# A change to a kernel

A Trainium2 kernel in Tile. Each change is traced through the code before it is run; then its result is given, and at the end why.

## The reference

~~~python
import numpy as np
import jax
import jax.numpy as jnp
def _softmax(x, axis=-1):
    return jax.nn.softmax(x, axis=axis)
def _gelu(x):
    return jax.nn.gelu(x, approximate=True)
def _silu(x):
    return jax.nn.silu(x)
def _sigmoid(x):
    return jax.nn.sigmoid(x)
def _layernorm(x, axis=-1, eps=1e-05):
    m = jnp.mean(x, axis=axis, keepdims=True)
    v = jnp.var(x, axis=axis, keepdims=True)
    return (x - m) / jnp.sqrt(v + eps)
def _scatter_add(tgt, idx, src, axis=0):
    return tgt.at[idx].add(src)
def _segment_sum(src, seg, n):
    return jax.ops.segment_sum(src, seg, n)
kernel_name = 'mk_gnn_preln_d2_gnn_r8_c01074'
def setup_inputs(seed: int=0):
    np.random.seed(seed)
    _w = jnp.asarray
    def _rec_inputs():
        import jax
        import jax.numpy as jnp
        _gk = jax.random.key(seed)
        x = -0.0005121 + 1.001 * jax.random.normal(jax.random.fold_in(_gk, 1), (12500, 64), jnp.float32)
        _s = jax.random.randint(jax.random.fold_in(_gk, 2), (100000,), 0, 12500, jnp.int32)
        _d = jax.random.randint(jax.random.fold_in(_gk, 3), (100000,), 0, 12500, jnp.int32)
        _loop = jnp.arange(12500, dtype=jnp.int32)
        src = jnp.concatenate([_s, _d, _loop])
        dst = jnp.concatenate([_d, _s, _loop])
        _o = jnp.argsort(dst, stable=True)
        src = src[_o]
        dst = dst[_o]
        edge_attr_8 = 0.000398945 + 1.00003 * jax.random.normal(jax.random.fold_in(_gk, 12), (212500, 8), jnp.float32)
        edge_type_16 = jax.random.randint(jax.random.fold_in(_gk, 14), (212500,), 0, 16, jnp.int32)
        return (x, src, dst, edge_attr_8, edge_type_16)
    x, src, dst, edge_attr_8, edge_type_16 = _rec_inputs()
    def _L0_gnn_setup():
        import jax, jax.numpy as jnp
        import numpy as np
        N_NODES = 6250
        N_EDGES = 100000
        D_IN = 64
        D_OUT = 64
        NUM_RELS = 16
        key = jax.random.key(seed)
        k1, k2, k3, k4, k5 = jax.random.split(key, 5)
        feat = jax.random.normal(k1, (N_NODES, D_IN), dtype=jnp.float32)
        weight = jax.random.normal(k2, (NUM_RELS, D_IN, D_OUT), dtype=jnp.float32) * 0.05
        src = jax.random.randint(k3, (N_EDGES,), 0, N_NODES, dtype=jnp.int32)
        dst = jax.random.randint(k4, (N_EDGES,), 0, N_NODES, dtype=jnp.int32)
        etypes = jax.random.randint(k5, (N_EDGES,), 0, NUM_RELS, dtype=jnp.int32)
        return {'feat': feat, 'weight': weight, 'src': src, 'dst': dst, 'etypes': etypes}
    _L0_gnn_all = _L0_gnn_setup()
    _L0_gnn_in = {k: v for k, v in _L0_gnn_all.items() if k in ('weight',)}
    del _L0_gnn_all
    def _L1_gnn_setup():
        import jax, jax.numpy as jnp
        import numpy as np
        N_NODES = 6250
        E_EDGES = 100000
        IN_F = 64
        OUT_F = 64
        EDGE_F = 8
        key = jax.random.key(seed)
        ks = jax.random.split(key, 6)
        x = jax.random.normal(ks[0], (N_NODES, IN_F), dtype=jnp.float32)
        edge_index = jax.random.randint(ks[1], (2, E_EDGES), 0, N_NODES, dtype=jnp.int64)
        edge_attr = jax.random.normal(ks[2], (E_EDGES, EDGE_F), dtype=jnp.float32)
        fan_in1 = 2 * IN_F + EDGE_F
        W1 = jax.random.normal(ks[3], (fan_in1, OUT_F), dtype=jnp.float32) / np.sqrt(fan_in1)
        b1 = jnp.zeros((OUT_F,), dtype=jnp.float32)
        W2 = jax.random.normal(ks[4], (OUT_F, OUT_F), dtype=jnp.float32) / np.sqrt(OUT_F)
        b2 = jnp.zeros((OUT_F,), dtype=jnp.float32)
        return {'x': x, 'edge_index': edge_index, 'edge_attr': edge_attr, 'W1': W1, 'b1': b1, 'W2': W2, 'b2': b2}
    _L1_gnn_all = _L1_gnn_setup()
    _L1_gnn_in = {k: v for k, v in _L1_gnn_all.items() if k in ('W1', 'b1', 'W2', 'b2')}
    del _L1_gnn_all
    return {'x': x, 'src': src, 'dst': dst, 'edge_attr_8': edge_attr_8, 'edge_type_16': edge_type_16, 'L0_gnn_weight': _L0_gnn_in['weight'], 'L1_gnn_W1': _L1_gnn_in['W1'], 'L1_gnn_b1': _L1_gnn_in['b1'], 'L1_gnn_W2': _L1_gnn_in['W2'], 'L1_gnn_b2': _L1_gnn_in['b2']}
def reference(x, src, dst, edge_attr_8, edge_type_16, L0_gnn_weight, L1_gnn_W1, L1_gnn_b1, L1_gnn_W2, L1_gnn_b2):
    import jax
    import jax.numpy as jnp
    def _L0_gnn_ref(feat, weight, src, dst, etypes):
        import jax, jax.numpy as jnp
        import numpy as np
        N_NODES = 6250
        N_EDGES = 100000
        D_IN = 64
        D_OUT = 64
        NUM_RELS = 16
        num_rels = weight.shape[0]
        h_src = feat[src]
        msg = jnp.zeros((h_src.shape[0], weight.shape[2]), dtype=feat.dtype)
        for r in range(num_rels):
            mask = etypes == r
            msg = msg + h_src * mask[:, None].astype(feat.dtype) @ weight[r]
        out = jax.ops.segment_sum(msg, dst, num_segments=feat.shape[0])
        return out
    def _L1_gnn_ref(x, edge_index, edge_attr, W1, b1, W2, b2):
        import jax, jax.numpy as jnp
        import numpy as np
        N_NODES = 6250
        E_EDGES = 100000
        IN_F = 64
        OUT_F = 64
        EDGE_F = 8
        src, dst = (edge_index[0], edge_index[1])
        msg_input = jnp.concatenate([x[src], x[dst], edge_attr], axis=1)
        h = jax.nn.relu(msg_input @ W1 + b1)
        msg = h @ W2 + b2
        out = jax.ops.segment_sum(msg, dst, num_segments=x.shape[0])
        return out
    edge_index = jnp.stack([src, dst])
    h = jnp.maximum(_layernorm(x, axis=-1), 0.0)
    x = x + _L0_gnn_ref(h, L0_gnn_weight, src, dst, edge_type_16)
    h = jnp.maximum(_layernorm(x, axis=-1), 0.0)
    x = x + _L1_gnn_ref(h, edge_index, edge_attr_8, L1_gnn_W1, L1_gnn_b1, L1_gnn_W2, L1_gnn_b2)
    return x
_drawn_inputs = setup_inputs
def setup_inputs(seed=0):
    import zlib
    import numpy as np
    out = dict(_drawn_inputs(seed))
    spreads = {'L1_gnn_b1': (0.0, 0.1), 'L1_gnn_b2': (0.0, 0.1)}
    factors = {}
    for name, (base, spread) in spreads.items():
        noise = np.random.default_rng([zlib.crc32(name.encode()), seed]).standard_normal(out[name].shape)
        drawn = base * np.exp(spread * noise) if base else spread * noise
        out[name] = jnp.asarray(drawn.astype(out[name].dtype))
    for name, factor in factors.items():
        out[name] = (out[name] * factor).astype(out[name].dtype)
    return out
~~~

## The kernel

This version passes the check below. Parts that the changes do not touch are left out, as marked.

~~~python
from contextlib import ExitStack, contextmanager
import numpy as np
import concourse.bacc as bacc
import concourse.bass as bass
import concourse.tile as tile
from concourse import mybir
from concourse._compat import with_exitstack
from concourse.bass_utils import run_bass_kernel_spmd
from concourse.masks import make_identity, make_upper_triangular
F32 = mybir.dt.float32
BF16 = mybir.dt.bfloat16
I32 = mybir.dt.int32
AF = mybir.ActivationFunctionType
ALU = mybir.AluOpType
AX = mybir.AxisListType
# ... lines 16 to 18 left out
P = 128
N = 12500
D = 64
R = 16
EA = 8
E = 212500
EPS = 1e-5
NB = -(-N // P)
LB = 14
# ... lines 28 to 32 left out
NT = 1664
EP = NT * P
PAD_DST = N
DA = D + 1
G = 4
W = 40
WT = 12
RW = R * WT
RH = R // 2
HW = RH * WT
AHEAD = 128
AHEAD2 = AHEAD + 28
NGR = NT // G
NTR = -(-E // P)
NTC = -(-(E - N) // P)
NGC = -(-NTC // G)
ROW = 208
# ... lines 50 to 55 stand in the diff
LROW = 416
LWIN = 672
LN = 32
LPARTS = EP // (P * LROW)
LOOPS_UPTO = [0, 2560, 5632, 8704, NB * P]
SRC = 1 << 14
MOVE = 1 << 19
# ... lines 63 to 73 stand in the diff
GS2 = 17
SLACK = 2
SN = BS * P
NFIN = NB // BS + 1
BLOCKS = [(BS * k, BS) for k in range(NFIN - 2)] + [(NB - 2, 1), (NB - 1, 1)]
# ... lines 79 to 92 stand in the diff
            most.append((x + ahead, ahead))
# ... lines 94 to 99 stand in the diff
        least.append((q * P * LROW, LOOPS_UPTO[q]))
# ... lines 101 to 107 stand in the diff
NG = NT // P
SB = 8
NS = -(-((EP + NB * (P - 1)) // P) // SB) * SB
NSB = NS // SB
CH = 17
assert NSB % CH == 0
JT = -(-NS // P)
REC = 4 + EA
def bc(ap, axis, n, shape):
# ... lines 117 to 123 stand in the diff
    keep = ctx.enter_context(tc.tile_pool(name="keep", bufs=1))
    dram = ctx.enter_context(tc.tile_pool(name="dram", bufs=1, space=DRAM))
    h_rows = dram.tile([NB * P, D], F32, name="h_rows")
    a_rows = dram.tile([NB * P, D], F32, name="a_rows")
    b_rows = dram.tile([NW, D], F32, name="b_rows")
    dst_l = dram.tile([NGR, G * P], BF16, name="dst_l")
    edges_c = dram.tile([EC * 2, 1], I32, name="edges_c")
    t_loop = dram.tile([NB * P, 1], F32, name="t_loop")
# ... lines 132 to 134 left out
    G_.iota(iota_n, pattern=[[1, P]], base=0, channel_multiplier=0, allow_small_or_imprecise_dtypes=True)
    eps = keep.tile([P, 1], F32, name="eps")
    V.memset(eps, EPS)
    x_sb = keep.tile([P, NB * D], F32, name="x_sb")
    x3 = x_sb.rearrange("p (b d) -> p b d", d=D)
    tail = N - (NB - 1) * P
    def load_x(b0, Q):
        full = min(b0 + LB, NB - 1)
        Q.dma_start(x3[:, b0:full, :], x[b0 * P : full * P].rearrange("(b p) d -> p b d", p=P))
        if b0 + LB == NB:
# ... lines 145 to 151 stand in the diff
    iota_s = keep.tile([P, RW], F32, name="iota_s")
    G_.iota(iota_s, pattern=[[1, RW]], base=0, channel_multiplier=0, allow_small_or_imprecise_dtypes=True)
    neg_w = keep.tile([W, 1], F32, name="neg_w")
    G_.iota(neg_w, pattern=[[0, 1]], base=0, channel_multiplier=-1, allow_small_or_imprecise_dtypes=True)
    def stats(pool, x_b, nb, name):
        st = pool.tile([P, nb, 6], F32, name=f"{name}_st")
        mv = pool.tile([P, nb, 2], F32, name=f"{name}_mv")
        rs = pool.tile([P, 2, nb], F32, name=f"{name}_rs")
        for k in range(nb):
            V.bn_stats(st[:, k, :], x_b[:, k, :])
        for k in range(nb):
            V.bn_aggr(mv[:, k, :], st[:, k, :])
        S.activation(rs[:, 0, :], mv[:, :, 1], AF.Sqrt, bias=eps, scale=1.0)
        V.reciprocal(rs[:, 1, :], rs[:, 0, :])
        return mv, rs[:, 1, :]
    def layer_norm(pool, b0, nb, name):
        shape = [P, nb, D]
        mv, rs = stats(pool, x3[:, b0 : b0 + nb, :], nb, name)
        h = pool.tile(shape, F32, name=f"{name}_h")
        V.tensor_tensor(h, x3[:, b0 : b0 + nb, :], bc(mv[:, :, 0], 2, D, shape), op=ALU.subtract)
        V.scalar_tensor_tensor(h, h, 0.0, bc(rs, 2, D, shape), op0=ALU.max, op1=ALU.mult)
# ... lines 173 to 186 left out
    def front(pool, xf):
        for k, nb in enumerate(FRONT):
            j0 = sum(FRONT[:k])
            x_b = xf[:, j0 : j0 + nb, :]
            mv, rs = stats(pool, x_b, nb, "r")
            off = pool.tile([P, nb], F32, name="r_off")
            last = V.scalar_tensor_tensor(off, mv[:, :, 0], -1.0, rs, op0=ALU.mult, op1=ALU.mult)
# ... lines 194 to 203 left out
    def in_order():
        with ExitStack() as c2:
            own = c2.enter_context(tc.tile_pool(name="own", bufs=1))
            land = c2.enter_context(tc.tile_pool(name="land", bufs=14))
            c3 = c2.enter_context(ExitStack())
            prep = c3.enter_context(tc.tile_pool(name="prep", bufs=2))
# ... lines 210 to 225 left out
            V_, S_, T_, Q_, P_ = (InOrder(e) for e in (V, S, T, nc.sync, G_))
            def load_rows(c, Q):
                firsts = first_of(rows_c[c], Q)
                w = prep.tile([P, 3, WIN + 1], I32, name="c_in")
                Q.dma_start(w, rows_c[c])
                return w, firsts
            def first_of(rows, Q):
                d = prep.tile([P // 2, 2], I32, name="r_first")
                Q.dma_start(d, rows[:, 0, :1].rearrange("(h p) o -> p (h o)", h=2))
# ... lines 235 to 240 stand in the diff
            src_c = own.tile([P, UPTO[-1]], I32, name="src_c")
            rsel = own.tile([P, RH], F32, name="rsel")
            G_.iota(rsel, pattern=[[2, RH]], base=0, channel_multiplier=0, allow_small_or_imprecise_dtypes=True)
            V.tensor_single_scalar(rsel[D:], rsel[D:], 1.0, op=ALU.add)
            place_c = own.tile([P // 2, PARTS, 2], F32, name="place_c")
            G_.iota(
                place_c,
                pattern=[[P * ROW, PARTS], [ROW, 2]],
                base=0,
                channel_multiplier=2 * ROW,
                allow_small_or_imprecise_dtypes=True,
# ... lines 252 to 276 stand in the diff
            for t in hid:
# ... lines 278 to 284 stand in the diff
            def weights_of_attributes():
                for t in b_win:
                    Q_.dma_start(t[W:, :], w1[2 * D :])
                    yield
            def local_targets():
                n = NGR // RB
                d = prep.tile([n, RB, G * P], I32, name="local_d", bufs=1)
                f = prep.tile([n, RB], I32, name="local_f", bufs=1)
                o = prep.tile([n, RB, G * P], BF16, name="local_o", bufs=1)
                Q_.dma_start(d, dst[:EP].rearrange("(n g e) -> n g e", n=n, g=RB))
                Q_.dma_start(f, first.rearrange("(n g) -> n g", n=n))
                yield from rest(8)
                for g in range(RB):
                    V_.tensor_tensor(o[:, g, :], d[:, g, :], f[:, g : g + 1].to_broadcast([n, G * P]), op=ALU.subtract)
                    yield
                Q_.dma_start(dst_l.rearrange("(n g) e -> n g e", n=n), o)
                Q_.dma_start(src_i, src_t)
# ... lines 302 to 323 left out
            def compact(c, rows, V, rest):
                d0 = prep.tile([P, 1], F32, name="c_d0")
                few = prep.tile([P, 1], F32, name="c_few")
                rows, firsts = rows
                at = prep.tile([P // 2, 2], F32, name="c_at")
                to = prep.tile([P // 2, 2], I32, name="c_to")
                f = prep.tile([P, 3, WIN + 1], F32, name="c_f", bufs=1)
                v = prep.tile([P, WIN], I32, name="c_v", bufs=1)
                move = prep.tile([P, WIN], I32, name="c_move", bufs=1)
                w = prep.tile([P, CL, 2], I32, name="c_out")
                dst_w, src_w, typ_w = rows[:, 0, :], rows[:, 1, :WIN], rows[:, 2, :WIN]
                past, m, word = f[:, 0, :], f[:, 1, :WIN], f[:, 2, :WIN]
                V.tensor_copy(d0, dst_w[:, :1])
                V.tensor_scalar(past, dst_w, d0, None, op0=ALU.subtract)
                yield
                V.tensor_tensor(m, past[:, 1:], past[:, :WIN], op=ALU.is_equal)
                V.tensor_tensor(m, m, past[:, :WIN], op=ALU.mult)
                yield
                V.tensor_scalar(word, typ_w, 1.0, 0.0, op0=ALU.add, op1=ALU.max)
                V.tensor_scalar(word, word, float(R + 1), float(SRC), op0=ALU.min, op1=ALU.mult)
                yield
                V.tensor_tensor(word, word, src_w, op=ALU.add)
                V.scalar_tensor_tensor(v, m, float(MOVE), word, op0=ALU.mult, op1=ALU.add)
                yield
                V.tensor_single_scalar(next(odds_of), past[:, WIN - 1 : WIN], float(WIN - 1 - CL), op=ALU.is_gt)
                V.tensor_single_scalar(few, past[:, ROW : ROW + 1], float(ROW - CL), op=ALU.is_lt)
                V.scalar_tensor_tensor(
                    next(odds_of), dst_w[:, ROW : ROW + 1], float(N), few, op0=ALU.is_lt, op1=ALU.mult
                )
                V.tensor_tensor(at, place_c[:, c, :], firsts, op=ALU.subtract)
                V.tensor_scalar(at, at, 0.0, float(EC - CL), op0=ALU.max, op1=ALU.min)
                V.tensor_single_scalar(to, at, 2.0, op=ALU.mult)
                yield
                for k in range(5):
                    n = 1 << k
                    V.tensor_single_scalar(move, v, MOVE << k, op=ALU.bitwise_and)
                    V.copy_predicated(v[:, : WIN - n], move[:, n:], v[:, n:])
                    yield
                V.tensor_single_scalar(w[:, :, 0], v[:, :CL], MOVE - 1, op=ALU.bitwise_and)
                V.tensor_single_scalar(move[:, :CL], v[:, :CL], 19, op=ALU.logical_shift_right)
                yield
                V.tensor_scalar(w[:, :, 1], move[:, :CL], d0, None, op0=ALU.add)
                yield from rest(8)
                yield from store(edges_c, to, w.rearrange("p c k -> p (c k)"), rest)
            def store(table, to, rows, rest, pause=16):
                for half in range(2):
                    P_.indirect_dma_start(
                        out=table[:, :],
                        out_offset=bass.IndirectOffsetOnAxis(ap=to[:, half : half + 1], axis=0),
                        in_=rows[half * P // 2 : (half + 1) * P // 2],
# ... lines 374 to 379 stand in the diff
                return w, first_of(rows_l[q], Q_)
            def loops(q, rows, pauses=(8, 16)):
                d0 = prep.tile([P, 1], F32, name="l_d0")
                few = prep.tile([P, 1], F32, name="l_few")
                rows, firsts = rows
                to = prep.tile([P // 2, 2], I32, name="l_to")
                f = prep.tile([P, 4, LWIN + 1], F32, name="l_f", bufs=1)
                top = prep.tile([P, LN], F32, name="l_top")
                top_i = prep.tile([P, LN], I32, name="l_top_i")
# ... lines 389 to 391 left out
                V_.tensor_scalar(past, dst_w, d0, None, op0=ALU.subtract)
                yield
                V_.tensor_tensor(ends, past[:, 1:], past[:, :LWIN], op=ALU.subtract)
                yield
                V_.tensor_scalar(typ, typ_w, 1.0, 0.0, op0=ALU.add, op1=ALU.max)
# ... lines 397 to 432 left out
            def load_tiles(c, Q):
                b0, b1 = UPTO[c], UPTO[c + 1]
                n = b1 - b0
                q = prep.tile([PMAX // 2, 2, P, 2], I32, name="t_in")
                row = prep.tile([1, 2, PMAX], I32, name="t_row")
                words = edges_c[2 * P * b0 : 2 * P * b1, :]
                Q.dma_start(q[: n // 2], words.rearrange("(r i e w) o -> r i e (w o)", i=2, e=P, w=2))
                Q.dma_start(row[:, 0, :n], words.rearrange("(t x) o -> o t x", x=2 * P)[:, :, 1])
                Q.dma_start(row[:, 1, :n], step_c[b0:b1].unsqueeze(0))
                return q, row
            def codes(c, q, row, psA, V, S, T, rest):
                b0, nt = UPTO[c], UPTO[c + 1] - UPTO[c]
                n = nt // 2
                i_ = prep.tile([PMAX // 2, 3, 2, P], I32, name="t_i", bufs=1)
                f = prep.tile([PMAX // 2, 3, 2, P], F32, name="t_f", bufs=1)
                most = prep.tile([PMAX // 2, 1], F32, name="t_most")
                code = prep.tile([P, PMAX], F32, name="code")
# ... lines 450 to 455 stand in the diff
                V.tensor_single_scalar(rel, word, 14, op=ALU.logical_shift_right)
                yield
                V.tensor_single_scalar(sf, low, float(N - 1), op=ALU.min)
                V.tensor_single_scalar(even, rel, 1, op=ALU.bitwise_and)
                yield
                V.tensor_tensor(d, q[:n, :, :, 1], bc(first_d, 2, P, [n, 2, P]), op=ALU.subtract)
                V.tensor_tensor(most[:n], d[:, 0, P - 1 :], d[:, 1, P - 1 :], op=ALU.max)
                V.tensor_single_scalar(next(odds_of)[:n], most[:n], float(WT), op=ALU.is_ge)
                yield
                V.scalar_tensor_tensor(d, rel, float(WT // 2), d, op0=ALU.mult, op1=ALU.add)
                V.scalar_tensor_tensor(d, even, -float(HW - WT // 2), d, op0=ALU.mult, op1=ALU.add)
                yield
# ... lines 468 to 473 stand in the diff
                V.tensor_tensor(places[:, :nt], row[:, 0, :nt], row[:, 1, :nt], op=ALU.subtract)
                V.tensor_scalar(
                    places[:, :nt], places[:, :nt], 0.0, float(SN + AHEAD - WT), op0=ALU.max, op1=ALU.min
                )
                yield from rest(2)
                yield from take(bank)
                turned = psA.tile([P, 2, 2, PMAX // 2], F32, name="hT", bufs=1)
                for k, t in enumerate((sf, d)):
# ... lines 482 to 485 left out
                V.tensor_copy(src_c[:, b0 : b0 + nt].rearrange("p (r i) -> p i r", i=2), turned[:, 0, :, :n])
# ... lines 487 to 494 left out
            def gather(table, idx, g, last):
                t = land.tile([P, G, D], F32, name="rows")
                tiles = [i for i in range(G) if g * G + i < last]
                for i in tiles:
                    k = g * G + i
                    P_.indirect_dma_start(
                        out=t[:, i, :],
                        out_offset=None,
                        in_=table,
                        in_offset=bass.IndirectOffsetOnAxis(ap=idx[:, k : k + 1], axis=0),
                    )
                return t, len(tiles)
            def relations(code, k, n):
                off = wk.tile([P, G, RW], BF16, name="off_r")
                oh = wk.tile([P, G, RW], F32, name="oh_r", bufs=L1_PE[0] + 2)
                for i in range(n):
                    S_.activation(off[:, i, :], iota_s, AF.Abs, bias=code[:, k + i : k + i + 1])
                S_.activation(oh[:, :n, :], off[:, :n, :], AF.Relu, bias=1.0, scale=-1.0)
                return oh
            def windows(row, k, top, engine, n=RG):
                with behind(engine.engine):
                    _, vals = nc.values_load_multi_w_load_instructions(
                        row[0:1, k : k + n],
                        engines=(engine.engine.engine,),
                        min_val=0,
                        max_val=top,
                        skip_runtime_bounds_check_because="no less than 0, and no more than the last place",
                    )
                return vals
# ... lines 524 to 526 left out
            def finish(k, psA):
# ... lines 528 to 547 left out
                st = wk.tile([P, nb, 6], F32, name="s_st")
                mv = wk.tile([P, nb, 2], F32, name="s_mv")
                rs = wk.tile([P, 2, nb], F32, name="s_rs")
# ... lines 551 to 589 left out
            codes_of = {}
# ... lines 591 to 594 left out
            def some(t, at, b0, n, psA):
# ... lines 596 to 600 left out
                rel = prep.tile([P, BS * P], F32, name="b_rel", bufs=3)
# ... lines 602 to 628 left out
            def verdict(psA):
                span = prep.tile([NGR // G, 2, G], I32, name="v_span", bufs=1)
                bad = prep.tile([NGR // G, G], F32, name="v_bad", bufs=1)
# ... lines 632 to 641 left out
                V_.scalar_tensor_tensor(
                    bad, span[:, 1, :], -float(W), span[:, 0, :], op0=ALU.add, op1=ALU.is_ge,
                    accum_out=next(odds_of)[: NGR // G],
                )
                for k, (n, op) in enumerate(((len(LEAST), ALU.is_lt), (len(MOST), ALU.is_gt))):
                    V_.scalar_tensor_tensor(
                        bad_l[:, :n], lim[:, k, 0, :n], 0.0, lim[:, k, 1, :n], op0=ALU.add, op1=op,
                        accum_out=next(odds_of)[:1],
# ... lines 650 to 659 left out
            def chain(*parts):
                for part in parts:
                    yield from part
            def prepare(c, psA):
                rows = load_rows(c, Q_)
                yield from rest(6)
                yield from compact(c, rows, V_, rest)
                yield from rest(16)
                q, row = load_tiles(c, Q_)
                yield from rest(10)
                yield from codes(c, q, row, psA, V_, S_, T_, rest)
            def more_loops(q):
                rows = load_loops(q)
# ... lines 673 to 678 stand in the diff
                    yield from more_loops(c // 2 + 1)
                if c == 1:
                    yield from local_targets()
                    yield from weights_of_attributes()
                yield from locals_of(c)
                if c + 1 == PARTS:
                    yield from verdict(psA)
            def first_layer(psA, loops_0):
                first_loops = loops(0, loops_0, (12, 4))
                for _ in range(16):
                    next(first_loops)
# ... lines 690 to 701 stand in the diff
                            pa_of[g][half * D : (half + 1) * D, i, :],
                            lhsT=rows_of[g][:, i, :],
                            rhs=oh_of[g][:, i, half * HW : (half + 1) * HW],
                            start=True,
                            stop=True,
                        )
# ... lines 708 to 740 stand in the diff
                                next(part)
                        if it == BEGIN - 1:
                            for _ in chain(*first_begin):
                                pass
                    now, adds = of_pe.get(it, []), of_add.get(it, [])
                    for g in now:
                        pa_of[g] = psA.tile([P, G, HW], F32, name="pa", bufs=4)
                    for j in range(max(len(now), len(adds))):
                        for i in range(G):
                            if j < len(now) and i < n_of[now[j]]:
# ... lines 751 to 754 left out
                            add(a, i)
                            for _ in range(1 if a <= FIN1[NREG - 1] else 2 if a <= FIN1[NFIN - 2] else 3):
                                next(open_step, None)
                            next(fresh, None)
# ... lines 759 to 794 left out
            def second_layer(ps):
# ... lines 796 to 798 left out
                a_of, n_of, oh_of, pz_of, hid_of, pa_of = {}, {}, {}, {}, {}, {}
                at, at_b = {}, {}
                of_z, of_hid, of_pe, of_add = (turns(lag, NGR) for lag in (L2_Z, L2_HID, L2_PE, L2_ADD))
                for it in range(NGR + L2_ADD[1]):
# ... lines 803 to 834 left out
                    for g in of_hid.get(it, []):
                        n = n_of[g]
                        if n:
# ... lines 838 to 840 left out
                            oh_of[g] = wk2.tile([P, G, W], F32, name="oh", bufs=5)
# ... lines 842 to 856 left out
                    next(open_step, None)
                    for g in of_add.get(it, []):
                        if n_of[g]:
                            if g % RG == 0:
                                at.update(enumerate(windows(place_row, g, SN + AHEAD2 - W, V_), g))
                            to = sums[STEP[g] % 2][:, bass.ds(at.pop(g), W)]
                            V_.tensor_tensor(to, to, pa_of.pop(g), op=ALU.add)
                        if g in FIN:
                            k = FIN.index(g)
                            for _ in open_step:
                                pass
                            if k + 1 < NFIN:
                                n = BLOCKS[k][1] * P
                                V_.tensor_copy(sums[(k + 1) % 2][:, :AHEAD2], sums[k % 2][:, n : n + AHEAD2])
                            open_step = results(k, ps)
                for _ in open_step:
                    pass
            with tc.tile_pool(name="own_ps1", bufs=1, space=PSUM) as psA:
# ... lines 875 to 882 stand in the diff
                for _ in codes(0, q, row, psA, V, S, T, lambda n: ()):
                    pass
                loops_0 = load_loops(0)
                for last_front in h_of:
                    pass
                last_ins[V] = last_front
                c4.close()
                wk = c3.enter_context(tc.tile_pool(name="first_wk", bufs=2))
                first_layer(psA, loops_0)
            c3.close()
            wk2 = c2.enter_context(tc.tile_pool(name="second_wk", bufs=2))
            last_ins.clear()
            with tc.tile_pool(name="own_ps2", bufs=1, space=PSUM) as psB:
                second_layer(psB)
    def in_any_order():
        for b0 in range(0, NB, XB):
            load_x(b0, nc.sync)
        with ExitStack() as c0:
# ... lines 901 to 905 left out
            early = c0.enter_context(tc.tile_pool(name="early", bufs=1))
            blk_row = early.tile([1, 2, P * JT], I32, name="blk_row")
            with ExitStack() as c1:
                big = c1.enter_context(tc.tile_pool(name="p1big", bufs=1))
                wk = c1.enter_context(tc.tile_pool(name="p1wk", bufs=2))
# ... lines 911 to 921 left out
                wrel = big.tile([D, R, D], F32, name="wrel")
# ... lines 923 to 936 left out
                ok = big.tile([P, NT], F32, name="ok")
# ... lines 938 to 952 left out
                OB = 16
# ... lines 954 to 1001 left out
                LB = 14
# ... lines 1003 to 1025 left out
                CB = 13
                n_batches = NT // OB
                for q in range(n_batches):
                    t0 = q * OB
                    if q % CB == 0:
                        cs = slice(t0, t0 + CB * OB)
                        at = wk.tile([P, CB * OB, EA], F32, name="at")
# ... lines 1033 to 1105 left out
            def gather(pool, table, rc, j0, col):
                t = pool.tile([P, SB, D], F32, name="rows_of", bufs=4)
                for i in range(SB):
                    G_.indirect_dma_start(
                        out=t[:, i, :],
                        out_offset=None,
                        in_=table,
                        in_offset=bass.IndirectOffsetOnAxis(ap=rc[:, j0 + i, col : col + 1], axis=0),
                    )
                return t
            def block_offsets(sb, k, engine):
                w = (D, DA)[k]
                _, vals = nc.values_load_multi_w_load_instructions(
# ... lines 1119 to 1125 left out
            with ExitStack() as c2:
                wk = c2.enter_context(tc.tile_pool(name="p2wk", bufs=2))
# ... lines 1128 to 1141 left out
            late = c0.enter_context(tc.tile_pool(name="late", bufs=1))
# ... lines 1143 to 1145 left out
            w1ab = late.tile([D, 2, D], F32, name="w1ab")
# ... lines 1147 to 1151 left out
            b1_bc = late.tile([P, D], F32, name="b1_bc")
            nc.scalar.dma_start(b1_bc, b1.unsqueeze(0).to_broadcast([P, D]))
            w2b = late.tile([DA, D], F32, name="w2b")
            nc.scalar.dma_start(w2b[:D, :], w2)
            nc.scalar.dma_start(w2b[D:DA, :], b2.unsqueeze(0))
            with ExitStack() as c3:
                wk = c3.enter_context(tc.tile_pool(name="p3wk", bufs=2))
                ps = c3.enter_context(tc.tile_pool(name="p3ps", bufs=2, space=PSUM))
                LB = 14
# ... lines 1161 to 1186 left out
            with ExitStack() as c4:
                wk = c4.enter_context(tc.tile_pool(name="p4wk", bufs=2))
# ... lines 1189 to 1228 left out
            with ExitStack() as c5:
                wk = c5.enter_context(tc.tile_pool(name="p5wk", bufs=3))
                ps = c5.enter_context(tc.tile_pool(name="p5ps", bufs=2, space=PSUM))
                LB = 7
                for b0 in range(0, NB, LB):
                    po = ps.tile([P, LB, D], F32, name="po")
                    for b in range(LB):
                        at = (b0 + b) * DA
# ... lines 1237 to 1250 left out
    bad = nc.values_load(flag[0:1, 0:1], min_val=0, max_val=1 << 20, skip_runtime_bounds_check_because="a count")
    with tc.If(bad > 0):
        in_any_order()
def kernel(x, src, dst, edge_attr_8, edge_type_16, L0_gnn_weight, L1_gnn_W1, L1_gnn_b1, L1_gnn_W2, L1_gnn_b2):
# ... lines 1255 to 1259 left out
    def by_tile(a):
        return np.ascontiguousarray(a.reshape(NT, P).T)
    dst_p = padded(dst, PAD_DST, EP + 2 * LROW)
    src_p, typ_p, attr_p = padded(src, 0, len(dst_p)), padded(edge_type_16, -1, len(dst_p)), padded(edge_attr_8, 0)
    def rows(parts, row, width):
        order = np.arange(parts * P).reshape(parts, P // 2, 2).transpose(0, 2, 1).reshape(-1)
        at = order[:, None] * row + np.arange(width + 1)
# ... lines 1267 to 1269 left out
    def limits(of):
        at, limit = np.array(of, np.int32).T
        return np.stack([dst_p[at], limit.astype(dst_p.dtype)])
    first = dst_p[: EP : G * P]
    last = first.copy()
    last[: E // (G * P)] = dst_p[G * P - 1 : E : G * P]
    last[E // (G * P)] = dst_p[E - 1]
    arrays = {
        "x": np.ascontiguousarray(x),
        "src": src_p[:EP],
        "dst": dst_p,
        "etype": typ_p[:EP],
        "attr": attr_p,
        "src_t": by_tile(src_p[:EP]),
        "dst_t": by_tile(dst_p[:EP]),
        "attr_t": np.ascontiguousarray(attr_p.T),
        "first": np.ascontiguousarray(first),
# ... lines 1287 to 1296 stand in the diff
        "w2": np.ascontiguousarray(L1_gnn_W2),
        "b2": np.ascontiguousarray(L1_gnn_b2),
    }
    nc = bacc.Bacc("TRN2", target_bir_lowering=False, num_devices=1)
    aps = {
        name: nc.dram_tensor(f"in_{name}", a.shape, mybir.dt.from_np(a.dtype), kind="ExternalInput").ap()
        for name, a in arrays.items()
    }
    out = nc.dram_tensor("out_0", (N, D), F32, kind="ExternalOutput").ap()
# ... lines 1306 to 1309 left out
~~~

## The check

Each version is built for the chip and then run in the instruction-level simulator with its race detector on. The run must end, and the outputs must be finite and agree with the reference within bounds. A version can fail by a data race, a semaphore race, a deadlock, NaN or inf, wrong values, a read of memory that it has not written, or a refusal by the build. The simulator fills memory that was never written with NaN and refuses most reads of bytes that still belong to an earlier tile. Tile gives a tile its slot at its first write; tiles of one tag take their slots in the order in which the code first writes them, while other ready work may be reordered; a deadlock over slots is found when the kernel is built.

## Change 1, to the kernel above

~~~diff
--- before.py
+++ after.py
@@ -50,6 +50,12 @@
 WIN = 224
 CL = 202
 PARTS = EP // (P * ROW)
+RAWG = 8
+RAWT = RAWG * G
+RAWE = RAWT * P
+CUT = 28
+SHIFT = RAWG - CUT // G
+NG1 = NGC + SHIFT
 UPTO = [0, 188, 384, 580, 776, 972, 1168, 1364, 2 * -(-NTC // 2)]
 PMAX = max(b - a for a, b in zip(UPTO, UPTO[1:]))
 EC = EP - N + P * 8 // 5 + 7
@@ -63,11 +69,11 @@
 L1_PE, L1_ADD = (2, 1), (5, 2)
 L2_Z, L2_HID, L2_PE, L2_ADD = (3, 1), (4, 1), (6, 1), (9, 1)
 BEGIN = 8
-def turns(lag, n, early=lambda g: 0):
+def turns(lag, n, early=lambda g: 0, before=0):
     most, least = lag
     of = {}
     for g in range(n):
-        of.setdefault(max(early(g), g + max(least, min(most, most - (g - (n - 40)) // 4))), []).append(g)
+        of.setdefault(max(early(g), g - before + max(least, min(most, most - (g - (n - 40)) // 4))), []).append(g)
     return of
 NW = NB * P + W
 BS = 2
@@ -79,14 +85,14 @@
 NREG = NFIN - 3
 FIN = [-(-GS2 * (k + 1) // 2) + SLACK - 1 for k in range(NREG)] + [408, 412, NGR - 1]
 STEP = [sum(f < g for f in FIN) for g in range(NGR)]
-FIN1 = [8 * (k + 1) + SLACK - 1 for k in range(NREG)] + [384, 388, NGC - 1]
-STEP1 = [sum(f < g for f in FIN1) for g in range(NGC)]
+FIN1 = [8 * (k + 1) + SLACK - 1 + SHIFT for k in range(NREG)] + [384 + SHIFT, 388 + SHIFT, NG1 - 1]
+STEP1 = [sum(f < g for f in FIN1) for g in range(NG1)]
 def bounds():
     least, most = [(0, 0)], [(0, 0)]
     for k in range(NFIN - 1):
         b0, nb = BLOCKS[k]
         end = (b0 + nb) * P
-        x = (FIN1[k] + 1) * G * P
+        x = (FIN1[k] + 1 - SHIFT) * G * P
         least.append((x + end, end))
         ahead = end + AHEAD - WT
         if x + ahead < E:
@@ -94,6 +100,8 @@
         x = (FIN[k] + 1) * G * P
         least.append((x, end))
         most.append((min(x, E) - 1, end + AHEAD2 - W))
+    most.append((RAWE, RAWE - CUT * P))
+    most.append((RAWE - 1, SN + AHEAD - WT))
     for c in range(1, PARTS):
         most.append((c * P * ROW, c * P * ROW - UPTO[c] * P))
     for q in range(1, LPARTS):
@@ -101,7 +109,7 @@
     return least, most
 LEAST, MOST = bounds()
 WE = W + EA
-NBW = 10
+NBW = 8
 RG = 8
 RB = 4
 NCH = 8
@@ -117,7 +125,7 @@
     return ap.unsqueeze(axis).to_broadcast(shape)
 @with_exitstack
 def gnn_kernel(
-    ctx: ExitStack, tc, x, src, dst, etype, attr, src_t, dst_t, attr_t, rows_c, rows_l, first, last, step_t, step_c, least, most, w_rel, w1, b1, w2, b2, out
+    ctx: ExitStack, tc, x, src, dst, etype, attr, src_t, dst_t, attr_t, rows_c, rows_l, raw_c, raw_f, first, last, step_t, step_c, least, most, w_rel, w1, b1, w2, b2, out
 ):
     nc = tc.nc
     V, S, G_, T = nc.vector, nc.scalar, nc.gpsimd, nc.tensor
@@ -145,7 +153,7 @@
             V.memset(x3[:, NB - 1, :], 0.0)
             Q.dma_start(x3[:tail, NB - 1, :], x[(NB - 1) * P :])
     flag = keep.tile([1, 1], I32, name="flag")
-    NCK = 3 * PARTS + 4 * LPARTS + 3
+    NCK = 3 * PARTS + 4 * LPARTS + 4
     odds = keep.tile([P, NCK], F32, name="odds")
     V.memset(odds, 0.0)
     odds_of = iter([odds[:, k : k + 1] for k in range(NCK)])
@@ -235,6 +243,20 @@
                 return d
             c4 = c3.enter_context(ExitStack())
             fr = c4.enter_context(tc.tile_pool(name="front", bufs=2))
+            raw = own.tile([P, 4, RAWT], I32, name="raw")
+            nc.sync.dma_start(raw, raw_c)
+            raw_rows = [own.tile([P, 2, G, D], F32, name=f"raw_rows{k}") for k in range(RAWG // 2)]
+            raw_tiles = iter(range(RAWT))
+            def gather_raw(n):
+                for _, k in zip(range(n), raw_tiles):
+                    g, i = divmod(k, G)
+                    P_.indirect_dma_start(
+                        out=raw_rows[g // 2][:, g % 2, i, :],
+                        out_offset=None,
+                        in_=x[:, :],
+                        in_offset=bass.IndirectOffsetOnAxis(ap=raw[:, 3, k : k + 1], axis=0),
+                    )
+                return ()
             rows_0 = load_rows(0, nc.sync)
             xf = load_front(fr)
             tables = [own.tile([P, RH, SN + AHEAD], F32, name=f"table{k}") for k in range(2)]
@@ -252,25 +274,15 @@
             )
             none = own.tile([1, NB * P - N], F32, name="none")
             G_.memset(none, -1.0)
-            G_.dma_start(t_loop[N:, :].rearrange("n o -> o n"), none)
             wrel = own.tile([P, RH, D], F32, name="wrel")
-            for k in range(2):
-                G_.dma_start(wrel[k * D : (k + 1) * D], w_rel[k::2].rearrange("r i o -> i r o"))
             local = own.tile([P, NT], F32, name="local")
             sums = [own.tile([DA, SN + AHEAD2], F32, name=f"sums{k}") for k in range(2)]
             first_row = own.tile([1, NGR], I32, name="first_row")
-            G_.dma_start(first_row, first.unsqueeze(0))
             src_i = own.tile([P, NT], I32, name="src_i")
             place_row = own.tile([1, NGR], I32, name="place_row")
-            G_.dma_start(place_row, step_t[::G].unsqueeze(0))
             w1ab = own.tile([P, 2, D], F32, name="w1ab")
-            for k in range(2):
-                G_.dma_start(w1ab[k * D : (k + 1) * D], w1[: 2 * D].rearrange("(k i) o -> i k o", k=2))
             b1_bc = own.tile([P, D], F32, name="b1_bc")
-            G_.dma_start(b1_bc, b1.unsqueeze(0).to_broadcast([P, D]))
             w2b = own.tile([DA, D], F32, name="w2b")
-            G_.dma_start(w2b[:D, :], w2)
-            G_.dma_start(w2b[D:DA, :], b2.unsqueeze(0))
             b_win = [own.tile([WE, D], F32, name=f"b_win{k}") for k in range(NBW)]
             NHID = 6
             hid = [own.tile([P, G, DA], F32, name=f"hid{k}") for k in range(NHID)]
@@ -278,7 +290,22 @@
                 G_.memset(t[:, :, D:], 1.0)
             zero = own.tile([W, D], F32, name="zero")
             G_.memset(zero, 0.0)
-            G_.dma_start(b_rows[NB * P :, :], zero)
+            def weights():
+                for k in range(2):
+                    Q_.dma_start(wrel[k * D : (k + 1) * D], w_rel[k::2].rearrange("r i o -> i r o"))
+                    Q_.dma_start(w1ab[k * D : (k + 1) * D], w1[: 2 * D].rearrange("(k i) o -> i k o", k=2))
+                    yield
+                Q_.dma_start(b1_bc, b1.unsqueeze(0).to_broadcast([P, D]))
+                Q_.dma_start(t_loop[N:, :].rearrange("n o -> o n"), none)
+                yield
+                Q_.dma_start(first_row, first.unsqueeze(0))
+                Q_.dma_start(place_row, step_t[::G].unsqueeze(0))
+                yield
+                Q_.dma_start(w2b[:D, :], w2)
+                Q_.dma_start(w2b[D:DA, :], b2.unsqueeze(0))
+                yield
+                Q_.dma_start(b_rows[NB * P :, :], zero)
+                yield
             def rest(n):
                 for _ in range(n):
                     yield
@@ -374,6 +401,54 @@
                         in_offset=None,
                     )
                     yield from rest(pause)
+            raw_code = own.tile([P, RAWT], F32, name="raw_code")
+            raw_places = own.tile([1, RAWT], I32, name="raw_places")
+            def codes_raw():
+                f = prep.tile([P, RAWT], I32, name="raw_f", bufs=1)
+                row = prep.tile([1, RAWT], I32, name="raw_r", bufs=1)
+                even = prep.tile([P, RAWT], I32, name="raw_e", bufs=1)
+                rel = prep.tile([P, RAWT], I32, name="raw_t", bufs=1)
+                d = prep.tile([P, RAWT], F32, name="raw_d", bufs=1)
+                ok = prep.tile([P, RAWT], F32, name="raw_ok", bufs=1)
+                bad = prep.tile([P, RAWT], F32, name="raw_bad", bufs=1)
+                Q_.dma_start(f, raw_f.unsqueeze(0).to_broadcast([P, RAWT]))
+                Q_.dma_start(row, raw_f.unsqueeze(0))
+                dst_r, next_r, typ_r = raw[:, 0], raw[:, 1], raw[:, 2]
+                V_.tensor_scalar(rel, typ_r, 1.0, 0.0, op0=ALU.add, op1=ALU.max)
+                V_.tensor_single_scalar(rel, rel, float(R + 1), op=ALU.min)
+                V_.tensor_single_scalar(even, rel, 1, op=ALU.bitwise_and)
+                yield
+                V_.tensor_tensor(ok, dst_r, next_r, op=ALU.is_equal)
+                V_.scalar_tensor_tensor(ok, rel, 1.0, ok, op0=ALU.is_ge, op1=ALU.mult)
+                V_.scalar_tensor_tensor(ok, rel, float(R), ok, op0=ALU.is_le, op1=ALU.mult)
+                yield
+                V_.tensor_tensor(d, dst_r, f, op=ALU.subtract)
+                V_.scalar_tensor_tensor(bad, d, float(WT), d, op0=ALU.is_ge, op1=ALU.mult, accum_out=next(odds_of))
+                V_.scalar_tensor_tensor(d, rel, float(WT // 2), d, op0=ALU.mult, op1=ALU.add)
+                yield
+                V_.scalar_tensor_tensor(d, even, -float(HW - WT // 2), d, op0=ALU.mult, op1=ALU.add)
+                V_.scalar_tensor_tensor(d, d, float(1 + HW - WT), ok, op0=ALU.add, op1=ALU.mult)
+                V_.tensor_scalar(raw_code, d, -1.0, 1.0, op0=ALU.mult, op1=ALU.add)
+                yield
+                V_.tensor_scalar(raw_places, row, 0.0, float(SN + AHEAD - WT), op0=ALU.max, op1=ALU.min)
+                yield
+            def rows_raw(k):
+                n = 2 * G
+                r = raw_rows[k].rearrange("p a g d -> p (a g) d")
+                st = prep.tile([P, n, 6], F32, name="raw_st")
+                mv = prep.tile([P, n, 2], F32, name="raw_mv")
+                rs = prep.tile([P, 3, n], F32, name="raw_rs")
+                for i in range(n):
+                    V_.bn_stats(st[:, i, :], r[:, i, :])
+                for i in range(n):
+                    V_.bn_aggr(mv[:, i, :], st[:, i, :])
+                S_.activation(rs[:, 0, :], mv[:, :, 1], AF.Sqrt, bias=eps, scale=1.0)
+                yield
+                V_.reciprocal(rs[:, 1, :], rs[:, 0, :])
+                V_.scalar_tensor_tensor(rs[:, 2, :], mv[:, :, 0], -1.0, rs[:, 1, :], op0=ALU.mult, op1=ALU.mult)
+                for i in range(n):
+                    S_.activation(r[:, i, :], r[:, i, :], AF.Relu, bias=rs[:, 2, i : i + 1], scale=rs[:, 1, i : i + 1])
+                yield
             def load_loops(q):
                 w = prep.tile([P, 3, LWIN + 1], I32, name="l_in", bufs=1)
                 Q_.dma_start(w, rows_l[q])
@@ -450,6 +525,10 @@
                 places = prep.tile([1, PMAX], I32, name="places")
                 codes_of[c] = code, places
                 word, first_d = q[:n, :, :, 0], q[:n, :, 0, 1]
+                if c == 0:
+                    place_w = prep.tile([PMAX // 2, 2, P], F32, name="t_place", bufs=1)[:n]
+                    G_.iota(place_w, pattern=[[P, 2], [1, P]], base=0, channel_multiplier=2 * P, allow_small_or_imprecise_dtypes=True)
+                    V.tensor_tensor(place_w, place_w, q[:n, :, :, 1], op=ALU.add)
                 low, rel, even = (i_[:n, k] for k in range(3))
                 sf, d, ok = (f[:n, k] for k in range(3))
                 V.tensor_single_scalar(low, word, SRC - 1, op=ALU.bitwise_and)
@@ -468,6 +547,8 @@
                 V.tensor_single_scalar(ok, rel, 1.0, op=ALU.is_ge)
                 V.scalar_tensor_tensor(ok, rel, float(R), ok, op0=ALU.is_le, op1=ALU.mult)
                 yield
+                if c == 0:
+                    V.scalar_tensor_tensor(ok, place_w, float(RAWE), ok, op0=ALU.is_ge, op1=ALU.mult)
                 V.scalar_tensor_tensor(d, d, float(1 + HW - WT), ok, op0=ALU.add, op1=ALU.mult)
                 V.tensor_scalar(d, d, -1.0, 1.0, op0=ALU.mult, op1=ALU.add)
                 yield
@@ -673,6 +754,8 @@
                 yield from rest(8)
                 yield from loops(q, rows)
             def beside_part(c, psA):
+                if c == 0:
+                    yield from weights()
                 if c + 1 < PARTS:
                     yield from prepare(c + 1, psA)
                 if c % 2 == 0 and c < 6:
@@ -690,12 +773,18 @@
                 first_begin = []
                 open_step, coming, fresh = iter(()), iter(()), iter(())
                 n_of, oh_of, rows_of, pa_of = {}, {}, {}, {}
-                of_pe = turns(L1_PE, NGC, lambda g: BEGIN + 1 + g // 2)
-                of_add = turns(L1_ADD, NGC, lambda g: BEGIN + 2 + g // 2)
-                of_oh = turns((0, 0), NGC, lambda g: BEGIN + g // 2 if g < 2 * BEGIN else 0)
+                of_pe = turns(L1_PE, NG1, lambda g: BEGIN + 1 + g // 2, RAWG)
+                of_add = turns(L1_ADD, NG1, lambda g: BEGIN + 2 + g // 2, RAWG)
+                of_oh = turns((0, 0), NG1, lambda g: BEGIN + g // 2, RAWG)
+                for g in range(RAWG):
+                    rows_of[g], n_of[g] = raw_rows[g // 2][:, g % 2], G
+                more = chain(codes_raw(), *(rows_raw(k) for k in range(RAWG // 2)))
                 def part_of(g):
-                    c = sum(g * G >= b for b in UPTO[1:])
-                    return c, g * G - UPTO[c]
+                    if g < RAWG:
+                        return (raw_code, raw_places), g * G, RAWT
+                    k = (g - SHIFT) * G
+                    c = sum(k >= b for b in UPTO[1:])
+                    return codes_of[c], k - UPTO[c], UPTO[c + 1] - UPTO[c]
                 def products(g, i):
                     for half in range(2):
                         T_.matmul(
@@ -708,33 +797,38 @@
                 def add(a, i):
                     k = a * G + i
                     if i < n_of[a]:
-                        ca, ka = part_of(a)
+                        of, ka, n = part_of(a)
                         ka += i
-                        if ka % RG == 0:
-                            n = min(RG, UPTO[ca + 1] - UPTO[ca] - ka)
-                            at.update(enumerate(windows(codes_of[ca][1], ka, SN + AHEAD - WT, V_, n), k))
+                        if k not in at:
+                            n = min(RG - ka % RG, n - ka)
+                            at.update(enumerate(windows(of[1], ka, SN + AHEAD - WT, V_, n), k))
                         to = tables[STEP1[a] % 2][:, :, bass.ds(at.pop(k), WT)]
                         V_.tensor_tensor(to, to, pa_of[a][:, i, :].rearrange("p (r n) -> p r n", r=RH), op=ALU.add)
                 at = {}
-                for it in range(NGC + L1_ADD[1]):
-                    g = it
-                    if g < NGC:
-                        c, kc = part_of(g)
-                        if kc == 0:
+                for it in range(NG1 - RAWG + L1_ADD[1]):
+                    g = it + RAWG
+                    if g < NG1:
+                        k = (g - SHIFT) * G
+                        if it == 0 or k in UPTO:
+                            c = sum(k >= b for b in UPTO[1:])
                             for _ in coming:
                                 next(fresh, None)
                             coming = beside_part(c, psA)
-                        if g % 56 == 16 and g // 56 < NB // LB:
-                            load_x(g // 56 * LB, Q_)
-                        rows_of[g], n_of[g] = gather(h_rows[:, :], src_c, g, NTC)
+                        if it % 56 == 4 and it // 56 < NB // LB:
+                            load_x(it // 56 * LB, Q_)
+                        rows_of[g], n_of[g] = gather(h_rows[:, :], src_c, g - SHIFT, NTC)
                     for g in of_oh.get(it, []):
-                        c, kc = part_of(g)
-                        oh_of[g] = relations(codes_of[c][0], kc, n_of[g])
+                        of, k, _ = part_of(g)
+                        oh_of[g] = relations(of[0], k, n_of[g])
                     if it < BEGIN:
                         for _ in range(G):
                             next(first_loops, None)
+                        for _ in range(2):
+                            next(more, None)
                         if it == BEGIN - 2:
                             for _ in first_loops:
+                                pass
+                            for _ in more:
                                 pass
                             first_begin = [begin(0, psA), some(tables[0], SN, BS, 1, psA), begin(1, psA)]
                             for part in first_begin:
@@ -875,8 +969,10 @@
                 h_of = front(fr, xf)
                 for _ in range(2):
                     next(h_of)
-                for _ in compact(0, rows_0, V, lambda n: ()):
+                gather_raw(9)
+                for _ in compact(0, rows_0, V, lambda n: gather_raw(4) if n > 8 else ()):
                     pass
+                gather_raw(RAWT)
                 q, row = load_tiles(0, nc.sync)
                 for _ in range(3):
                     next(h_of)
@@ -1287,10 +1383,14 @@
         "last": last,
         "rows_c": rows(PARTS, ROW, WIN),
         "rows_l": rows(LPARTS, LROW, LWIN),
+        "raw_c": np.ascontiguousarray(
+            np.stack([by_tile(a)[:, :RAWT] for a in (dst_p[:EP], dst_p[1 : EP + 1], typ_p[:EP], src_p[:EP])], 1)
+        ),
+        "raw_f": np.ascontiguousarray(dst_p[:RAWE:P]),
         "least": limits(LEAST),
         "most": limits(MOST),
         "step_t": np.repeat(np.array([BLOCKS[k][0] * P for k in STEP], np.int32), G),
-        "step_c": np.repeat(np.array([BLOCKS[k][0] * P for k in STEP1], np.int32), G),
+        "step_c": np.repeat(np.array([BLOCKS[k][0] * P for k in STEP1[SHIFT:]], np.int32), G),
         "w_rel": np.ascontiguousarray(L0_gnn_weight),
         "w1": np.ascontiguousarray(L1_gnn_W1),
         "b1": np.ascontiguousarray(L1_gnn_b1),
~~~

### Trace

1. Hunks in order.
- Constants: `RAWG`=8, `RAWT`=32, `RAWE`=4096, `CUT`=28, `SHIFT`=8−7=1. `NTC`=ceil(200000/128)=1563, `NGC`=391, `NG1`=392.
- `turns` gains `before`; `FIN1`, `STEP1` move by `SHIFT`; `bounds` undoes it and adds two `most` limits.
- `NBW` 10→8; inputs `raw_c`, `raw_f`; `NCK`+1.
- `own` tiles `raw` [P,4,32] I32, four `raw_rows` [P,2,4,64]; `gather_raw` from `x` on `P_`.
- Weight, `t_loop` tail, `first_row`, `place_row` and `b_rows` tail DMAs move from `G_` into `weights()` on `Q_`.
- `raw_code`, `raw_places`, `codes_raw`, `rows_raw`.
- `codes`, `c == 0`: `place_w` masks early edges.
- `beside_part(0)` starts with `weights()`.
- `first_layer`: groups 0–7 raw, group g≥8 is compact group g−1; `load_x` at `it % 56 == 4`.
- `gather_raw` calls around `compact(0)`; host arrays; `step_c` from `STEP1[SHIFT:]`.

2. Are all 32 raw tiles gathered before use? `gather_raw(9)` takes 0–8. `zip(range(n), raw_tiles)` exhausts `range` first, so no tile is dropped. `compact(0)` calls `rest(8)` (not >8) and `rest(16)` twice: 9–12, 13–16. `gather_raw(RAWT)` takes 17–31. `raw[:, 3]` is `src_p`, below 12500, inside `x`. `nc.sync.dma_start(raw, raw_c)` precedes all of these in code.

3. Is each edge counted once? Nodes are sorted, each ends with its self loop, since `_loop` is concatenated last and the sort is stable. Raw `ok = is_equal(dst_r, next_r)` drops that last edge, as `compact` does. A kept edge at position p with target d sits at compact place p−d, so `place_w` = place + dst = p; the iota gives 256r+128i+e, matching `"(r i e w)"`. `is_ge RAWE` keeps p≥4096, raw keeps p<4096. Skipped compact tiles 0–27 are places below 3584. An edge with p≥4096 has place ≥4096−dst[4096]; the limit `(RAWE, RAWE - CUT * P)` demands dst[4096]≤512. At 17 edges a node it is about 241, so place ≈3855 lies in tile 30; tiles 28 and 29 are masked wholly, tile 30 in part. The split holds.

4. Windows of raw tiles. `bad` fires at `d >= WT` (12). A raw tile holds 128 edges, about 7.5 nodes; `d` reaches about 8, and 12 needs eleven nodes with under 128 edges against a mean of 187. `raw_places` = dst of the tile's first edge, with no step: groups 0–7 have `STEP1`=0 because `FIN1[0]`=8+2−1+1=10. `SN`=256, and `tables[0]` is `SN + AHEAD`=384 wide; the clamp is 372, the value ≤241. A false alarm would run `in_any_order()` as well, after `in_order()`. The code formula equals that of `codes`: rel=1 gives 6−90+85=1, code 0, relation slot 0. `NCK` gains one column for the one new `next(odds_of)`.

5. `part_of` and `add`. g=8: k=28, c=0, offset 28, n=188. `a*G+i`=32 is not in `at`: n=min(8−4,160)=4, keys 32–35; then ka=32, n=8. Part 1 begins at k=188, g=48; ka=184 loads min(8,4)=4. Last g=391: k=1560, c=7, offset 196, n=1564−1364=200; `n_of`=3, its values come with the eight loaded at g=390, one unused. `step_c` has 391·4=1564 entries = `UPTO[-1]`, and `STEP1[j+1]` equals the old `STEP1[j]`, the same index `add` uses. Raw: ka=0,8,16,24 load 8 each.

6. Schedule. `of_oh`: max(8+g//2, g−8): g=0,1→8; g=8→12; g=31→23; g=32→24; g=33→25. Each compact group's gather (it=g−8) comes no later than its one-hot. The last add is g=391 at 383+2=385; the loop runs range(392−8+2)=386. `more` has 5+4·2=13 yields, 12 steps by it=5, drained at it=6, before `relations` at it=8. The in-place `Relu` with scale 1/σ and bias −μ/σ is relu of the layer norm.

7. Slots. `land` has 14: group 8 is gathered at it=0 and read at max(13, 2)=13; group 21 takes the fourteenth slot at it=13, group 22 at it=14 waits on group 8, already issued. Group 9: it=13 too; group 10: it=14, needed free at it=16. `oh_r` has 4: two written at it, read at it+1, as 8+g//2 and 9+g//2 give. `pa` has 4: written at 9+g//2, added at 10+g//2; g=24 adds at max(22,21), g=27 at max(23,24)=24 after its product at 22; g=31 product 25, add 28; g=33 product 27, add 30. At it=27 live are 29(add 26, gone), 30, 31, 32, 33: four, with 30 added in that trip. No slot waits on a later instruction in these counts.

8. Who writes `wrel`, `w1ab`, `b1_bc` before the first read? `coming = beside_part(0, psA)` is made at it=0. The printed lines advance `coming` in one place, `for _ in coming:` at the next `k in UPTO`, k=188, g=48, it=40. Meanwhile `FIN1[0]`=10 is added at it=max(15,7)=15, and `finish(0)`, the step that consumes the tables with the relation weights, is stepped through `open_step` from there. Whether `coming` is also stepped per trip lies in lines left out (751–754, 759–794), as do the bodies of `finish` and `begin`. A printed constraint bears on it: `more_loops(1)` runs inside `beside_part(0)`, fills `t_loop` from node 2560 on only, and `prepare(1)` needs only be done by k=188, so a drain at it=40 alone is not excluded by those. Against it, the `rest(6)`, `rest(16)` pauses in `prepare` and the pairing `next(fresh, None)` show a generator meant to be interleaved with other work. `weights()` comes first and has six yields, so any stepping from it=0 issues `wrel` and `w1ab` on the first step. `begin` at it=6 reads loop types, whose tail `t_loop[N:]` concerns block 97, written on the third step. The printed lines show no read ahead of these writes.

9. `load_x` moves. it=4 loads blocks 0–13, before `begin` at it=6; later loads at 60, …, 340 (7 in all, `NB // LB`=7). Blocks 14–15 finish at `FIN1[7]`=66, it≈63, after 60; blocks 84–85 at `FIN1[42]`=346, it≈343, after 340; with the lag falling only from g=352, 338+5=343 stands. A `begin` for block 14 issued one step earlier (add of g=58, it=55) would precede the load. In the old loop that add came at 57+5=62 against a load at 72, so a read that early did not exist there; the old finish at 65+5=70 also preceded 72, which shows `x3` is read later still, and the new margin is larger by five trips.

10. Operands and space. `accum_out=next(odds_of)` spans 128 partitions like `bad`; all inputs start at partition 0; `bitwise_and` is I32 to I32. The iota writes SBUF on GpSimd, up to 24063, exact in fp32. `weights()` casts nothing, so the sync queue is legal; `f` broadcasts on the source side, 128 rows. Growth per partition: `raw_rows` 8192 B, `raw` 512, `t_place` 1024, small tiles about 2 KiB, less 512 for `b_win`. The total cannot be formed from the printed lines; `NBW`'s use is left out.

11. Weighing. No certain fault appears. Possible ones, by order met: about 11 KiB more SBUF at build; eight `b_win` tiles proving too few; a weight read before `weights()` is stepped. The riskiest new access is the read of `wrel`, closed by `yield from weights()` at the head of `beside_part(0)`. The forecast is a pass.

Verdict before the run: it passes the check (chance of passing: 66 in 100).

### Result

The version passed the check. It also gave the right result on a Trainium2 chip.

## Why change 1 passed

A near version gave wrong values:

~~~text
output 0 (12500, 64): relative error 2.070e-01 (under 2e-2 is asked for); farthest at (591, 20): -49.98486328125 for -19.758930206298828
~~~

From that version to this one:

~~~diff
--- before.py
+++ after.py
@@ -1391,5 +1391,5 @@
         "most": limits(MOST),
         "step_t": np.repeat(np.array([BLOCKS[k][0] * P for k in STEP], np.int32), G),
-        "step_c": np.repeat(np.array([BLOCKS[k][0] * P for k in STEP1], np.int32), G),
+        "step_c": np.repeat(np.array([BLOCKS[k][0] * P for k in STEP1[SHIFT:]], np.int32), G),
         "w_rel": np.ascontiguousarray(L0_gnn_weight),
         "w1": np.ascontiguousarray(L1_gnn_W1),
~~~

The weak point is that the first layer now has two group numberings. Groups 0–7 are raw, and loop group g ≥ 8 is compact group g − `SHIFT`, with `SHIFT` = 1. `add` picks its table with `tables[STEP1[a] % 2]`, by loop group. The place inside that table comes from `codes`, as first target minus `step_c[b0:b1]`, by compact tile. The rule, from the code, is that both must name the same step. `STEP1[SHIFT:]` does this: compact group j gets `STEP1[j + 1]`.

The near version kept `STEP1` unsliced. The two differ wherever j is in `FIN1`: j = 10, 18, and so on. For j = 10, `add` uses step 1, but `step_c` gives base 0 instead of 256. That group's targets lie near node 320, so its sums land 256 columns too far on, near node 576. For j = 18 the base is 256 short again: its targets lie near nodes 576 to 608, so its places are again about 320 to 352, under the clamp at `SN + AHEAD - WT` = 372, and those nodes lose these sums to nodes 256 further on. Nothing unwritten is read, so the values stay finite and wrong: relative error 2.070e-01. The farthest row, 591, likely received the sums of group 10; the message does not name the group.

The trace in hindsight. The forecast was right. Step 5 decided it: `step_c` has 391·4 = 1564 entries and matches the index `add` uses.

Step 7 holds on a recount. Group 29 is added at max(24, 26) = 26, group 30 at max(25, 27) = 27, and the products at it=27 belong to group 33, so groups 30 to 33 are live, which is four. Step 8 is false in one point: the first step of `weights()` issues only the `k` = 0 halves of `wrel` and `w1ab`, and the other halves follow on the second step. In step 9 the lag first falls at g = 356, not 352, which leaves 343 standing.

Step 8 rested on left-out lines for the stepping of `coming`, and step 9 inferred the read of `x3` from old timings. The pass settles space, `NBW` = 8 and the weight order. The weights were named riskiest; the near version failed at `step_c`.

To carry over. When a change shifts a loop's group numbering, list every table indexed by group, host arrays included, and check at the step boundaries that the device index and the host index name the same step.
